# Rewriting the Vector engine's step counter (semaphore increment plus wait) as a closure in the two-layer recurrent kernel

A Trainium2 kernel in raw Bass, reviewed for correctness before it was run.

## The reference

~~~python
import numpy as np
import jax
import jax.numpy as jnp
def _softmax(x, axis=-1):
    return jax.nn.softmax(x, axis=axis)
def _gelu(x):
    return jax.nn.gelu(x, approximate=True)
def _silu(x):
    return jax.nn.silu(x)
def _sigmoid(x):
    return jax.nn.sigmoid(x)
def _layernorm(x, axis=-1, eps=1e-05):
    m = jnp.mean(x, axis=axis, keepdims=True)
    v = jnp.var(x, axis=axis, keepdims=True)
    return (x - m) / jnp.sqrt(v + eps)
def _scatter_add(tgt, idx, src, axis=0):
    return tgt.at[idx].add(src)
def _segment_sum(src, seg, n):
    return jax.ops.segment_sum(src, seg, n)
kernel_name = 'mk_recurrent_d2_jaxref_r8_a81fc7'
def setup_inputs(seed: int=0):
    np.random.seed(seed)
    _w = jnp.asarray
    def _L0_attn_setup():
        import jax, jax.numpy as jnp
        import numpy as np
        D = 128
        HS = 64
        H = D // HS
        B, T = (4, 256)
        EPS = 1e-05
        def _reference_tuple_inner(x, ln_g, ln_b, Wx, Ww, bw, Wk, Wv, Wr, Wo):
            Bb, Tt, C = x.shape
            nh, hs = (C // HS, HS)
            mu = x.mean(-1, keepdims=True)
            var = x.var(-1, keepdims=True)
            xn = (x - mu) / jnp.sqrt(var + EPS) * ln_g + ln_b
            w = jax.nn.sigmoid(xn @ Wx @ Ww + bw).reshape(Bb, Tt, nh, hs)
            k = (xn @ Wk).reshape(Bb, Tt, nh, hs)
            v = (xn @ Wv).reshape(Bb, Tt, nh, hs)
            r = jax.nn.sigmoid(xn @ Wr).reshape(Bb, Tt, nh, hs)
            def step(state, inp):
                kt, vt, wt, rt = inp
                state = (1.0 - wt)[..., None] * state + kt[..., None] * vt[..., None, :]
                out = jnp.einsum('bhd,bhde->bhe', rt, state)
                return (state, out)
            init = jnp.zeros((Bb, nh, hs, hs), x.dtype)
            tm = lambda a: jnp.moveaxis(a, 1, 0)
            state, outs = jax.lax.scan(step, init, (tm(k), tm(v), tm(w), tm(r)))
            y = jnp.moveaxis(outs, 0, 1).reshape(Bb, Tt, C) @ Wo
            return (y, state)
        key = jax.random.key(seed)
        ks = jax.random.split(key, 8)
        s = 1.0 / np.sqrt(D)
        mk = lambda k: jax.random.normal(k, (D, D), jnp.float32) * s
        return {'x': jax.random.normal(ks[0], (B, T, D), jnp.float32), 'ln_g': jnp.ones((D,), jnp.float32), 'ln_b': jnp.zeros((D,), jnp.float32), 'Wx': mk(ks[1]), 'Ww': mk(ks[2]), 'bw': jnp.zeros((D,), jnp.float32), 'Wk': mk(ks[3]), 'Wv': mk(ks[4]), 'Wr': mk(ks[5]), 'Wo': mk(ks[6])}
    _L0_attn_in = _L0_attn_setup()
    def _L0_ffn_setup():
        import jax, jax.numpy as jnp
        import numpy as np
        TOP_K = 2
        key = jax.random.key(seed)
        k1, k2, k3, k4 = jax.random.split(key, 4)
        B, S, D = (2, 256, 128)
        E, W = (8, 128)
        x = jax.random.normal(k1, (B, S, D), dtype=jnp.float32)
        router_w = jax.random.normal(k2, (E, D), dtype=jnp.float32) * 0.02
        w1 = jax.random.normal(k3, (D, E * W), dtype=jnp.float32) * 0.02
        w2 = jax.random.normal(k4, (E * W, D), dtype=jnp.float32) * 0.02
        return {'x': x, 'router_w': router_w, 'w1': w1, 'w2': w2}
    _L0_ffn_in = _L0_ffn_setup()
    def _L1_attn_setup():
        import jax, jax.numpy as jnp
        import numpy as np
        DIM = 128
        H = 16
        HD = DIM // H
        EPS_DENOM = 1e-06
        EPS_LN = 1e-05
        key = jax.random.key(seed)
        ks = jax.random.split(key, 8)
        B, N = (4, 512)
        s = 1.0 / np.sqrt(DIM)
        return {'x': jax.random.normal(ks[0], (B, N, DIM), dtype=jnp.float32), 'Wq': jax.random.normal(ks[1], (DIM, DIM), dtype=jnp.float32) * s, 'bq': jnp.zeros((DIM,), dtype=jnp.float32), 'Wk': jax.random.normal(ks[2], (DIM, DIM), dtype=jnp.float32) * s, 'bk': jnp.zeros((DIM,), dtype=jnp.float32), 'Wv': jax.random.normal(ks[3], (DIM, DIM), dtype=jnp.float32) * s, 'bv': jnp.zeros((DIM,), dtype=jnp.float32), 'gamma': jnp.ones((DIM,), dtype=jnp.float32), 'beta': jnp.zeros((DIM,), dtype=jnp.float32)}
    _L1_attn_in = _L1_attn_setup()
    def _L1_ffn_setup():
        import jax, jax.numpy as jnp
        import numpy as np
        DIM = 128
        def _reference_tuple_inner(x, W_r, W_k, W_v, mu_r, mu_k):
            B, T, C = x.shape
            x_prev = jnp.concatenate([jnp.zeros((B, 1, C), x.dtype), x[:, :-1, :]], axis=1)
            xr = mu_r * x + (1.0 - mu_r) * x_prev
            xk = mu_k * x + (1.0 - mu_k) * x_prev
            r = jax.nn.sigmoid(jnp.einsum('btc,dc->btd', xr, W_r))
            k = jnp.einsum('btc,dc->btd', xk, W_k)
            k_act = jnp.square(jax.nn.relu(k))
            out = r * jnp.einsum('btc,dc->btd', k_act, W_v)
            new_state = x[:, -1, :]
            return (out, new_state)
        key = jax.random.key(seed)
        ks = jax.random.split(key, 6)
        B, T, C = (8, 256, DIM)
        x = jax.random.normal(ks[0], (B, T, C), dtype=jnp.float32)
        s = 1.0 / np.sqrt(C)
        W_r = jax.random.uniform(ks[1], (C, C), jnp.float32, -s, s)
        W_k = jax.random.uniform(ks[2], (C, C), jnp.float32, -s, s)
        W_v = jax.random.uniform(ks[3], (C, C), jnp.float32, -s, s)
        mu_r = jax.random.uniform(ks[4], (C,), jnp.float32)
        mu_k = jax.random.uniform(ks[5], (C,), jnp.float32)
        return {'x': x, 'W_r': W_r, 'W_k': W_k, 'W_v': W_v, 'mu_r': mu_r, 'mu_k': mu_k}
    _L1_ffn_in = _L1_ffn_setup()
    _d = {'L0_attn_x': _L0_attn_in['x'], 'L0_attn_ln_g': _L0_attn_in['ln_g'], 'L0_attn_ln_b': _L0_attn_in['ln_b'], 'L0_attn_Wx': _L0_attn_in['Wx'], 'L0_attn_Ww': _L0_attn_in['Ww'], 'L0_attn_bw': _L0_attn_in['bw'], 'L0_attn_Wk': _L0_attn_in['Wk'], 'L0_attn_Wv': _L0_attn_in['Wv'], 'L0_attn_Wr': _L0_attn_in['Wr'], 'L0_attn_Wo': _L0_attn_in['Wo'], 'L0_ffn_router_w': _L0_ffn_in['router_w'], 'L0_ffn_w1': _L0_ffn_in['w1'], 'L0_ffn_w2': _L0_ffn_in['w2'], 'L1_attn_Wq': _L1_attn_in['Wq'], 'L1_attn_bq': _L1_attn_in['bq'], 'L1_attn_Wk': _L1_attn_in['Wk'], 'L1_attn_bk': _L1_attn_in['bk'], 'L1_attn_Wv': _L1_attn_in['Wv'], 'L1_attn_bv': _L1_attn_in['bv'], 'L1_attn_gamma': _L1_attn_in['gamma'], 'L1_attn_beta': _L1_attn_in['beta'], 'L1_ffn_W_r': _L1_ffn_in['W_r'], 'L1_ffn_W_k': _L1_ffn_in['W_k'], 'L1_ffn_W_v': _L1_ffn_in['W_v'], 'L1_ffn_mu_r': _L1_ffn_in['mu_r'], 'L1_ffn_mu_k': _L1_ffn_in['mu_k']}
    _x0 = _d['L0_attn_x']
    _d['L0_attn_x'] = jax.random.normal(jax.random.fold_in(jax.random.key(seed), 1), (32, 256, 128), dtype=_x0.dtype)
    del _x0
    return _d
def reference(L0_attn_x, L0_attn_ln_g, L0_attn_ln_b, L0_attn_Wx, L0_attn_Ww, L0_attn_bw, L0_attn_Wk, L0_attn_Wv, L0_attn_Wr, L0_attn_Wo, L0_ffn_router_w, L0_ffn_w1, L0_ffn_w2, L1_attn_Wq, L1_attn_bq, L1_attn_Wk, L1_attn_bk, L1_attn_Wv, L1_attn_bv, L1_attn_gamma, L1_attn_beta, L1_ffn_W_r, L1_ffn_W_k, L1_ffn_W_v, L1_ffn_mu_r, L1_ffn_mu_k):
    def _L0_attn_ref(x, ln_g, ln_b, Wx, Ww, bw, Wk, Wv, Wr, Wo):
        import jax, jax.numpy as jnp
        import numpy as np
        D = 128
        HS = 64
        H = D // HS
        B, T = (4, 256)
        EPS = 1e-05
        def _reference_tuple_inner(x, ln_g, ln_b, Wx, Ww, bw, Wk, Wv, Wr, Wo):
            Bb, Tt, C = x.shape
            nh, hs = (C // HS, HS)
            mu = x.mean(-1, keepdims=True)
            var = x.var(-1, keepdims=True)
            xn = (x - mu) / jnp.sqrt(var + EPS) * ln_g + ln_b
            w = jax.nn.sigmoid(xn @ Wx @ Ww + bw).reshape(Bb, Tt, nh, hs)
            k = (xn @ Wk).reshape(Bb, Tt, nh, hs)
            v = (xn @ Wv).reshape(Bb, Tt, nh, hs)
            r = jax.nn.sigmoid(xn @ Wr).reshape(Bb, Tt, nh, hs)
            def step(state, inp):
                kt, vt, wt, rt = inp
                state = (1.0 - wt)[..., None] * state + kt[..., None] * vt[..., None, :]
                out = jnp.einsum('bhd,bhde->bhe', rt, state)
                return (state, out)
            init = jnp.zeros((Bb, nh, hs, hs), x.dtype)
            tm = lambda a: jnp.moveaxis(a, 1, 0)
            state, outs = jax.lax.scan(step, init, (tm(k), tm(v), tm(w), tm(r)))
            y = jnp.moveaxis(outs, 0, 1).reshape(Bb, Tt, C) @ Wo
            return (y, state)
        return _reference_tuple_inner(x, ln_g, ln_b, Wx, Ww, bw, Wk, Wv, Wr, Wo)[0]
    def _L0_ffn_ref(x, router_w, w1, w2):
        import jax, jax.numpy as jnp
        import numpy as np
        TOP_K = 2
        B, S, D = x.shape
        E = router_w.shape[0]
        W = w1.shape[1] // E
        T = B * S
        xf = x.reshape(T, D)
        router_logits = jnp.einsum('td,ed->te', xf, router_w)
        router_probs = jax.nn.sigmoid(router_logits.astype(jnp.float32))
        top_w, sel = jax.lax.top_k(router_probs, TOP_K)
        top_w = top_w / (top_w.sum(axis=-1, keepdims=True) + 1e-20)
        top_w = top_w.astype(x.dtype)
        W1e = w1.reshape(D, E, W).transpose(1, 0, 2)
        W2e = w2.reshape(E, W, D)
        h = jnp.einsum('td,edw->etw', xf, W1e)
        a = jnp.square(jax.nn.relu(h))
        y = jnp.einsum('etw,ewd->etd', a, W2e)
        cw = jnp.zeros((T, E), dtype=x.dtype).at[jnp.arange(T)[:, None], sel].set(top_w)
        out = jnp.einsum('etd,te->td', y, cw)
        return out.reshape(B, S, D)
    def _L1_attn_ref(x, Wq, bq, Wk, bk, Wv, bv, gamma, beta):
        import jax, jax.numpy as jnp
        import numpy as np
        DIM = 128
        H = 16
        HD = DIM // H
        EPS_DENOM = 1e-06
        EPS_LN = 1e-05
        B, N, C = x.shape
        q = (x @ Wq.T + bq).reshape(B, N, H, HD)
        k = (x @ Wk.T + bk).reshape(B, N, H, HD)
        v = (x @ Wv.T + bv).reshape(B, N, H, HD)
        q = jax.nn.relu(q)
        k = jax.nn.relu(k)
        kv = jnp.einsum('bnhd,bnhp->bhdp', k, v)
        k_sum = k.sum(axis=1)
        denom = jnp.einsum('bnhd,bhd->bnh', q, k_sum)
        denom = jnp.maximum(denom, EPS_DENOM)[..., None]
        ctx = jnp.einsum('bnhd,bhdp->bnhp', q, kv)
        out = (ctx / denom).reshape(B, N, C)
        y = out + x
        mu = y.mean(axis=-1, keepdims=True)
        var = y.var(axis=-1, keepdims=True)
        return (y - mu) / jnp.sqrt(var + EPS_LN) * gamma + beta
    def _L1_ffn_ref(x, W_r, W_k, W_v, mu_r, mu_k):
        import jax, jax.numpy as jnp
        import numpy as np
        DIM = 128
        def _reference_tuple_inner(x, W_r, W_k, W_v, mu_r, mu_k):
            B, T, C = x.shape
            x_prev = jnp.concatenate([jnp.zeros((B, 1, C), x.dtype), x[:, :-1, :]], axis=1)
            xr = mu_r * x + (1.0 - mu_r) * x_prev
            xk = mu_k * x + (1.0 - mu_k) * x_prev
            r = jax.nn.sigmoid(jnp.einsum('btc,dc->btd', xr, W_r))
            k = jnp.einsum('btc,dc->btd', xk, W_k)
            k_act = jnp.square(jax.nn.relu(k))
            out = r * jnp.einsum('btc,dc->btd', k_act, W_v)
            new_state = x[:, -1, :]
            return (out, new_state)
        return _reference_tuple_inner(x, W_r, W_k, W_v, mu_r, mu_k)[0]
    x = L0_attn_x
    xn = _layernorm(x, axis=-1)
    s = _L0_attn_ref(xn, L0_attn_ln_g, L0_attn_ln_b, L0_attn_Wx, L0_attn_Ww, L0_attn_bw, L0_attn_Wk, L0_attn_Wv, L0_attn_Wr, L0_attn_Wo)
    g = _silu(_L0_ffn_ref(xn, L0_ffn_router_w, L0_ffn_w1, L0_ffn_w2))
    x = x + s * g
    xn = _layernorm(x, axis=-1)
    s = _L1_attn_ref(xn, L1_attn_Wq, L1_attn_bq, L1_attn_Wk, L1_attn_bk, L1_attn_Wv, L1_attn_bv, L1_attn_gamma, L1_attn_beta)
    g = _silu(_L1_ffn_ref(xn, L1_ffn_W_r, L1_ffn_W_k, L1_ffn_W_v, L1_ffn_mu_r, L1_ffn_mu_k))
    x = x + s * g
    return x
_drawn_inputs = setup_inputs
def setup_inputs(seed=0):
    import zlib
    import numpy as np
    out = dict(_drawn_inputs(seed))
    spreads = {'L0_attn_ln_g': (1.0, 0.6),
     'L0_attn_ln_b': (0.0, 0.8),
     'L0_attn_bw': (0.0, 0.8),
     'L1_attn_bq': (0.0, 0.8),
     'L1_attn_bk': (0.0, 0.8),
     'L1_attn_bv': (0.0, 0.8),
     'L1_attn_gamma': (1.0, 0.6),
     'L1_attn_beta': (0.0, 0.8)}
    factors = {'L0_attn_Wx': 8.0,
     'L0_attn_Ww': 8.0,
     'L0_attn_Wr': 5.067,
     'L1_attn_Wq': 8.0,
     'L1_attn_Wk': 8.0,
     'L1_attn_Wv': 8.0,
     'L1_ffn_W_r': 5.855,
     'L1_ffn_mu_r': 8.0}
    for name, (base, spread) in spreads.items():
        noise = np.random.default_rng([zlib.crc32(name.encode()), seed]).standard_normal(out[name].shape)
        drawn = base * np.exp(spread * noise) if base else spread * noise
        out[name] = jnp.asarray(drawn.astype(out[name].dtype))
    for name, factor in factors.items():
        out[name] = (out[name] * factor).astype(out[name].dtype)
    return out
~~~

## The kernel before

This version passed the check below.

Parts that the change does not touch are left out, as marked.

~~~python
from contextlib import ExitStack
import numpy as np
import concourse.bass as bass
from concourse import mybir
ALU = mybir.AluOpType
ACT = mybir.ActivationFunctionType
F32 = mybir.dt.float32
U32 = mybir.dt.uint32
P = 128
B, T = 32, 256
TILES = 4
G = TILES * P
SEQ = G // T
CH = T // P
LANES = 2
TURNS = B * T // (LANES * G)
NH, HS = 2, 64
LEVELS = 7
E, W = 8, 128
AH, AD = 16, 8
EPS = 1e-5
EPS_DENOM = 1e-6
FILLS = {
    "c0": ["xnT", "decay", "r", "vw_hi", "level0", "level2", "level4", "level6", "y"],
    "c1": ["znT", "k", "vw_lo", "route_diag", "level1", "level3", "level5", "level7"],
    "h": [f"h{e}" for e in range(E)] + ["q", "kv_hi", "ffn_r", "ffn_v", "ctx_hi"],
    "y": [f"y{e}" for e in range(E)] + ["xn1T", "kv_lo", "ffn_k", "kvm", "ctx_lo"],
}
WHERE = {name: (bank, n + 1) for bank, names in FILLS.items() for n, name in enumerate(names)}
COLUMNS = ["ln_g", "ln_b", "bw", "bq", "mu_r", "mu_k"]
ROWS = ["bkv", "gamma", "beta"]
STATS_AT, BIAS_AT, NORM_AT = 2, 4, 5
OUT_AT = 0
class Steps:
    def __init__(self, eng, signal, per):
        self.eng, self.signal, self.per, self.n = eng, signal, per, 0
    def __call__(self, i, ins):
        self.n = self.n % self.per + 1
        ins.then_inc(self.signal, 1)
        self.eng.wait_ge(self.signal, i * self.per + self.n)
def build(nc, x, w, out):
    x_tiles = x.rearrange("b (c p) d -> p (b c) d", p=P)
    out_tiles = out.rearrange("b (c p) d -> p (b c) d", p=P)
    with ExitStack() as ctx:
        def sb(name, shape, dt=F32):
            return ctx.enter_context(nc.sbuf_tensor(name, shape, dt))
        def lanes(name, shape, dt=F32):
            return [sb(f"{name}{g}", shape, dt) for g in range(LANES)]
        def sem(name):
            return ctx.enter_context(nc.semaphore(name))
        def sems(name):
            return [sem(f"{name}{g}") for g in range(LANES)]
        WT = {n: sb("w_" + n, list(w[n].shape)) for n in w if n not in COLUMNS + ROWS}
        COL = {n: sb("c_" + n, [P, 1]) for n in COLUMNS}
        ROW = {n: sb("r_" + n, [P, w[n].shape[1]]) for n in ROWS}
        neg_bw = sb("neg_bw", [P, 1])
        warm = sb("warm", [P, 1])
        w_decay = sb("w_decay", [P, P])
        w_vo = sb("w_vo", [P, NH * P])
        minus_half = sb("minus_half", [P, 2, TILES])
        x_in = lanes("x_in", [P, TILES, P])
        x_res = lanes("x_res", [P, TILES, P])
        stats = lanes("stats", [P, TILES, 6])
        mv = lanes("mv", [P, TILES, 2])
        ve = lanes("ve", [P, TILES])
        rs = lanes("rs", [P, TILES])
        stats_x = lanes("stats_x", [P, TILES, 6])
        mv_x = lanes("mv_x", [P, TILES, 2])
        ve_x = lanes("ve_x", [P, 2, TILES])
        inv_x = lanes("inv_x", [P, TILES])
        rs_x = lanes("rs_x", [P, 2, TILES])
        bias_x = lanes("bias_x", [P, TILES])
        weighted = [lanes(f"weighted{n}_", [P, TILES, P]) for n in range(2)]
        xn = lanes("xn", [P, TILES, P])
        zn = lanes("zn", [P, TILES, P])
        xnT = lanes("xnT", [P, G])
        znT = lanes("znT", [P, G])
        decay = lanes("decay", [P, G])
        r_sig = lanes("r_sig", [P, G])
        kF = lanes("kF", [P, G])
        rF = lanes("rF", [P, NH, G])
        rk = lanes("rk", [P, G])
        tot = [lanes(f"tot{l}_", [P, G >> l]) for l in range(1, LEVELS)]
        a_diag = lanes("a_diag", [P, TILES, NH, P])
        a_off = lanes("a_off", [P, SEQ, NH, P])
        vw = lanes("vw", [P, TILES, NH * P])
        probs = lanes("probs", [P, TILES, 16])
        top = lanes("top", [P, TILES, E])
        pick = lanes("pick", [P, TILES, E])
        rest = lanes("rest", [P, TILES, 16])
        den = lanes("den", [P, TILES])
        cw = lanes("cw", [P, TILES, E])
        u = lanes("u", [P, G])
        act_sq = lanes("act_sq", [P, G])
        moe = lanes("moe", [P, TILES, P])
        sig0 = lanes("sig0", [P, TILES, P])
        gate0 = lanes("gate0", [P, TILES, P])
        x1 = lanes("x1", [P, TILES, P])
        xn1 = lanes("xn1", [P, TILES, P])
        xn1T = lanes("xn1T", [P, SEQ, T + 1])
        diff = lanes("diff", [P, SEQ, T])
        xr = lanes("xr", [P, SEQ, T])
        xk = lanes("xk", [P, SEQ, T])
        qT = lanes("qT", [P, G])
        k_pre = lanes("k_pre", [P, TILES, P])
        k_tok = lanes("k_tok", [P, TILES, P])
        v_tok = lanes("v_tok", [P, TILES, P + 1])
        kvm = lanes("kvm", [P, SEQ, P + AH])
        rden = lanes("rden", [P, TILES, AH])
        dmax = lanes("dmax", [P, TILES, AH])
        att = lanes("att", [P, TILES, P])
        ysum = lanes("ysum", [P, TILES, P])
        centred = att
        s2 = lanes("s2", [P, TILES, P])
        gate1 = lanes("gate1", [P, TILES, P])
        r2 = lanes("r2", [P, TILES, P])
        ku = lanes("ku", [P, G])
        ksq = lanes("ksq", [P, G])
        f2 = lanes("f2", [P, TILES, P])
        sig1 = lanes("sig1", [P, TILES, P])
        o_out = lanes("o_out", [P, TILES, P])
        bank = {b: [ctx.enter_context(nc.psum_tensor(f"bank_{b}{g}", [P, 512], F32))
                    for g in range(LANES)] for b in FILLS}
        filled = {b: sems(f"filled_{b}") for b in FILLS}
        free = {b: sems(f"free_{b}") for b in FILLS}
        loaded = sem("loaded")
        prep_mm = sem("prep_mm")
        prep_done = sem("prep_done")
        memset_done = sem("memset_done")
        x_loaded = sems("x_loaded")
        res_loaded = sems("res_loaded")
        stored = sems("stored")
        dve_step, dve_front_step = sem("dve_step"), sem("dve_front_step")
        dve_passed = sem("dve_passed")
        names = ["act_sq", "bias0", "cw", "gate0", "gate1", "kF_level", "k_pre", "k_tok", "ksq", "moe", "mv0", "mv1", "mv2", "out", "probs", "rF0", "rF_level", "rk", "rstd0", "rstd1", "rstd2", "s2", "sig0", "sig1", "tot_level", "x1", "xk", "xn", "xn1", "xr", "zn"]
        done = {n: sems(n + "_done") for n in names}
        block = ctx.enter_context(nc.Block())
        def full(eng, i, g, name):
            b, k = WHERE[name]
            eng.wait_ge(filled[b][g], i * len(FILLS[b]) + k)
        def writable(eng, i, g, name):
            b, k = WHERE[name]
            eng.wait_ge(free[b][g], i * len(FILLS[b]) + k)
        def drained(eng, i, g, name):
            b, k = WHERE[name]
            eng.wait_ge(free[b][g], i * len(FILLS[b]) + k + 1)
        def stand_alone(eng):
            eng.sem_inc(dve_passed, 1)
        def fills(ins, g, name):
            ins.then_inc(filled[WHERE[name][0]][g], 1)
        def drains(ins, g, name):
            ins.then_inc(free[WHERE[name][0]][g], 1)
        def at(name, g):
            return bank[WHERE[name][0]][g]
        def ready(eng, i, g, name, k=1, per=1):
            eng.wait_ge(done[name][g], i * per + k)
        n_loads = len(w)
        @block.sync
# ... lines 159 to 199 left out
        def _(pe):
# ... lines 201 to 215 left out
            def product(i, g, name, weight, moving):
                writable(pe, i, g, name)
                fills(mm(at(name, g)[:], weight, moving, start=True, stop=True), g, name)
            def token_product(i, g, name, tokT, weight, tiles, step):
                writable(pe, i, g, name)
                n = weight.shape[1]
                for m, j in enumerate(tiles):
                    last = mm(at(name, g)[:, m * step:m * step + n], tokT[:, j * P:(j + 1) * P], weight,
                              start=True, stop=True)
                fills(last, g, name)
# ... lines 226 to 393 left out
        def _(act):
# ... lines 395 to 412 left out
                    act.wait_ge(filled[b][g], i * len(FILLS[b]) + k)
                af(act_sq[g][:], u[g][:], ACT.Square).then_inc(done["act_sq"][g], 1)
            both = range(LANES)
            def front_norm(i, g):
                ready(act, i, g, "bias0")
                for j in range(TILES):
                    last = af(xn[g][:, j, :], x_in[g][:, j, :], ACT.Identity, scale=rs_x[g][:, 0, j:j + 1],
                              bias=bias_x[g][:, j:j + 1])
                last.then_inc(done["xn"][g], 1)
                ready(act, i, g, "xn")
                for j in range(TILES):
                    last = af(zn[g][:, j, :], xn[g][:, j, :], ACT.Copy, scale=rs_x[g][:, 1, j:j + 1])
                last.then_inc(done["zn"][g], 1)
            def front_first(i):
                for g in both:
                    drain(i, g, "xnT", xnT[g][:], ACT.Copy)
                    drain(i, g, "znT", znT[g][:], ACT.Identity, bias=COL["ln_b"][:], scale=COL["ln_g"][:])
                for g in both:
                    drain(i, g, "decay", decay[g][:], ACT.Sigmoid, bias=neg_bw[:], scale=-1.0)
                    drain(i, g, "k", kF[g][:], ACT.Copy)
                for g in both:
                    drain(i, g, "r", r_sig[g][:], ACT.Sigmoid)
            def front_values(i):
                for g in both:
                    drain(i, g, "vw_lo", vw[g][:, 0:2, :].rearrange("p j n -> p (j n)"), ACT.Copy)
                    drain(i, g, "vw_hi", vw[g][:, 2:4, :].rearrange("p j n -> p (j n)"), ACT.Copy)
            def front_route(i):
                for g in both:
                    full(act, i, g, "route_diag")
                    af(probs[g][:, :, 0:E], at("route_diag", g)[:, 0:TILES * E].rearrange(
                        "p (j e) -> p j e", e=E), ACT.Sigmoid).then_inc(done["probs"][g], 1)
            def main(i, next_front):
                for e in range(E):
                    for g in both:
                        expert_act(i, g, e)
                    for g in both:
                        if e == NORM_AT + g and next_front:
                            front_norm(i + 1, g)
                for g in both:
                    drain(i, g, "level7", a_off[g][:].rearrange("p s h t -> p (s h t)"), ACT.Copy)
                for g in both:
                    ready(act, i, g, "moe", E - 1, E - 1)
                    af(sig0[g][:], moe[g][:], ACT.Sigmoid).then_inc(done["sig0"][g], 1)
            def tail_start(i):
                for g in both:
                    full(act, i, g, "xn1T")
                    for s in range(SEQ):
                        ins = af(xn1T[g][:, s, 1:], at("xn1T", g)[:, s * T:(s + 1) * T], ACT.Copy)
                    drains(ins, g, "xn1T")
                for g in both:
                    drain(i, g, "q", qT[g][:], ACT.Relu, bias=COL["bq"][:])
                for g in both:
                    for m in range(2):
                        ready(act, i, g, "k_pre", m + 1, 2)
                        af(k_tok[g][:, 2 * m:2 * m + 2, :], k_pre[g][:, 2 * m:2 * m + 2, :], ACT.Relu
                           ).then_inc(done["k_tok"][g], 1)
            def tail_ffn(i):
                for g in both:
                    drain(i, g, "ffn_k", ku[g][:], ACT.Relu)
                    drained(act, i, g, "ffn_k")
                    af(ksq[g][:], ku[g][:], ACT.Square).then_inc(done["ksq"][g], 1)
                    drain(i, g, "ffn_r", r2[g][:].rearrange("p j n -> p (j n)"), ACT.Sigmoid)
            def tail_end(i):
                for g in both:
                    drained(act, i, g, "ffn_v")
                    af(sig1[g][:], f2[g][:], ACT.Sigmoid).then_inc(done["sig1"][g], 1)
            for g in both:
                front_norm(0, g)
            front_first(0)
            front_values(0)
            front_route(0)
            def turn(i):
                main(i, True)
                front_first(i + 1)
                tail_start(i)
                front_values(i + 1)
                tail_ffn(i)
                front_route(i + 1)
                tail_end(i)
            turn(0)
            with act.Fori(1, TURNS - 1) as i:
                turn(i)
            main(TURNS - 1, False)
            tail_start(TURNS - 1)
            tail_ffn(TURNS - 1)
            tail_end(TURNS - 1)
        DVE_STEPS, DVE_FRONT_STEPS = LANES * 12, LANES * 9
        @block.vector
        def _(dve):
            tt, ts, stt = nc.vector.tensor_tensor, nc.vector.tensor_scalar, nc.vector.scalar_tensor_tensor
            for g in range(LANES):
                nc.vector.memset(rF[g][:], 0.0)
                nc.vector.memset(a_diag[g][:], 0.0)
                nc.vector.memset(xn1T[g][:], 0.0)
                nc.vector.memset(v_tok[g][:], 1.0)
                nc.vector.memset(probs[g][:], -1.0)
                nc.vector.memset(pick[g][:], -1.0)
            nc.vector.memset(minus_half[:], -0.5).then_inc(memset_done, 1)
            dve.wait_ge(memset_done, 1)
            dve.wait_ge(loaded, 16 * n_loads)
            dve.wait_ge(prep_done, 4)
            for g in range(LANES):
                for b in FILLS:
                    dve.sem_inc(free[b][g], 1)
                dve.sem_inc(stored[g], 16)
            step = Steps(dve, dve_step, DVE_STEPS)
            front_step = Steps(dve, dve_front_step, DVE_FRONT_STEPS)
            def moments(i, g, src, st, out, passed_on):
                for j in range(TILES):
                    last = nc.vector.bn_stats(st[g][:, j, :], src[:, j, :])
                passed_on(i, last)
                stand_alone(dve)
                for j in range(TILES):
                    last = nc.vector.bn_aggr(out[g][:, j, :], st[g][:, j, :])
                passed_on(i, last)
            def tail_moments(i, g, src, name):
                moments(i, g, src, stats, mv, step)
                ts(ve[g][:], mv[g][:, :, 1], EPS, None, ALU.add).then_inc(done[name][g], 1)
            def normalise(i, g, o, src, mean, scale, name):
                for j in range(TILES):
                    last = ts(o[:, j, :], src[:, j, :], mean[:, j:j + 1], scale[:, j:j + 1],
                              ALU.subtract, ALU.mult)
                last.then_inc(done[name][g], 1)
            def level_scores(i, g, l):
                half = 1 << l
                full(dve, i, g, f"level{l}")
                drained(dve, i, g, f"level{l - 1}" if l else "route_diag")
                o = a_diag[g][:].rearrange("p j h (n two k) -> p (j h) n two k", two=2, k=half)[:, :, :, 1, :]
                ps = at(f"level{l}", g)[:].rearrange("p (m n k) -> p m n k", m=TILES * NH, k=half)
                m = WT["level_mask"][:, l * HS:(l + 1) * HS].bitcast(U32).rearrange(
                    "p (n k) -> p n k", k=half).unsqueeze(1).to_broadcast([P, TILES * NH, HS // half, half])
                stand_alone(dve)
                ins = nc.vector.copy_predicated(o, m, ps)
                drains(ins, g, f"level{l}")
            def grow_r(i, g, l):
                half = 1 << l
                full(dve, i, g, f"level{l}")
                if l:
                    ready(dve, i, g, "tot_level", l, LEVELS - 1)
                    dve.wait_ge(done["rF_level"][g], i * LEVELS + l)
                t = decay[g] if l == 0 else tot[l - 1][g]
                right = rF[g][:].rearrange("p h (n two k) -> p h n two k", two=2, k=half)[:, :, :, 1, :]
                left_tot = t[:].rearrange("p (n two) -> p n two", two=2)[:, :, 0:1]
                left_tot = left_tot.unsqueeze(1).to_broadcast([P, NH, G // (2 * half), half])
                tt(right, right, left_tot, ALU.mult).then_inc(done["rF_level"][g], 1)
            def weigh(i, g, e):
                full(dve, i, g, f"y{e}")
                if e > 2:
                    ready(dve, i, g, "moe", e - 2, E - 1)
                o = weighted[e % 2][g] if e else moe[g]
                drains(tt(o[:], at(f"y{e}", g)[:].rearrange("p (j n) -> p j n", j=TILES),
                          cw[g][:, :, e:e + 1].to_broadcast([P, TILES, P]), ALU.mult), g, f"y{e}")
            def route(i, g):
                ready(dve, i, g, "probs")
                stand_alone(dve)
                for j in range(TILES):
                    last = nc.vector.max(top[g][:, j, :], probs[g][:, j, 0:E])
                front_step(i, last)
                nc.vector.tensor_copy(pick[g][:, :, 0:2], top[g][:, :, 0:2])
                front_step(i, tt(den[g][:], top[g][:, :, 0], top[g][:, :, 1], ALU.add))
                ts(den[g][:], den[g][:], 1e-20, None, ALU.add)
                for j in range(TILES):
                    last = nc.vector.match_replace(rest[g][:, j, :], pick[g][:, j, :], probs[g][:, j, :], 0.0)
                front_step(i, last)
                nc.vector.reciprocal(den[g][:], den[g][:])
                front_step(i, tt(cw[g][:], probs[g][:, :, 0:E], rest[g][:, :, 0:E], ALU.subtract))
                tt(cw[g][:], cw[g][:], den[g][:].unsqueeze(2).to_broadcast([P, TILES, E]), ALU.mult
                   ).then_inc(done["cw"][g], 1)
                ready(dve, i, g, "cw")
            both = range(LANES)
            def front_stats(i, g):
                dve.wait_ge(x_loaded[g], 16 * i + 16)
                moments(i, g, x_in[g], stats_x, mv_x, front_step)
                var = mv_x[g][:, :, 1]
                front_step(i, ts(ve_x[g][:, 0, :], var, EPS, None, ALU.add))
                front_step(i, nc.vector.reciprocal(inv_x[g][:], ve_x[g][:, 0, :]))
                front_step(i, tt(inv_x[g][:], inv_x[g][:], var, ALU.mult))
                ts(ve_x[g][:, 1, :], inv_x[g][:], EPS, None, ALU.add).then_inc(done["mv0"][g], 1)
            def front_bias(i, g):
                ready(dve, i, g, "rstd0")
                stt(bias_x[g][:], mv_x[g][:, :, 0], -1.0, rs_x[g][:, 0, :], ALU.mult, ALU.mult
                    ).then_inc(done["bias0"][g], 1)
            def front_r(i):
                for g in both:
                    drained(dve, i, g, "r")
                    drained(dve, i, g, "decay")
                    for h in range(NH):
                        rows = slice(h * HS, (h + 1) * HS)
                        last = tt(rF[g][rows, h, :], r_sig[g][rows, :], decay[g][rows, :], ALU.mult)
                    last.then_inc(done["rF0"][g], 1)
            def front_diag(i):
                for g in both:
                    full(dve, i, g, "route_diag")
                    ready(dve, i, g, "probs")
                    d = at("route_diag", g)[:, 64:64 + TILES * NH].unsqueeze(2).to_broadcast([P, TILES * NH, P])
                    m = WT["ident"][:].bitcast(U32).unsqueeze(1).to_broadcast([P, TILES * NH, P])
                    stand_alone(dve)
                    ins = nc.vector.copy_predicated(a_diag[g][:].rearrange("p j h t -> p (j h) t"), m, d)
                    drains(ins, g, "route_diag")
            def front_route(i):
                for g in both:
                    route(i, g)
            def start(i):
                for g in both:
                    ready(dve, i, g, "rF0")
                    grow_r(i, g, 0)
                    level_scores(i, g, 0)
            def main(i, next_front, last_out=True):
                for n in range(E):
                    for g in both:
                        if 0 < n < LEVELS:
                            grow_r(i, g, n)
# ... lines 625 to 627 left out
                    for g in both:
                        if last_out and n == OUT_AT + g:
                            tail_out(i - 1, g)
                        if next_front and n == STATS_AT + g:
                            front_stats(i + 1, g)
                        if next_front and n == BIAS_AT + g:
                            front_bias(i + 1, g)
            def tail_x1(i):
# ... lines 636 to 646 left out
            def tail_xn1(i):
                for g in both:
                    ready(dve, i, g, "rstd1")
                    normalise(i, g, xn1[g], x1[g], mv[g][:, :, 0], rs[g][:], "xn1")
            def tail_shift(i, g):
                drained(dve, i, g, "xn1T")
                prev = xn1T[g][:, :, 0:T]
                step(i, tt(diff[g][:], xn1T[g][:, :, 1:], prev, ALU.subtract))
                stt(xk[g][:], diff[g][:], COL["mu_k"][:], prev, ALU.mult, ALU.add
                    ).then_inc(done["xk"][g], 1)
                stt(xr[g][:], diff[g][:], COL["mu_r"][:], prev, ALU.mult, ALU.add
                    ).then_inc(done["xr"][g], 1)
            def tail_kv(i, g):
                for m, name in enumerate(("kv_lo", "kv_hi")):
                    full(dve, i, g, name)
                    ps = at(name, g)[:].rearrange("p (j n) -> p j n", n=2 * P)
                    js = slice(2 * m, 2 * m + 2)
                    tt(k_pre[g][:, js, :], ps[:, :, 0:P],
                       ROW["bkv"][:, 0:P].unsqueeze(1).to_broadcast([P, 2, P]), ALU.add
                       ).then_inc(done["k_pre"][g], 1)
                    drains(tt(v_tok[g][:, js, 0:P], ps[:, :, P:2 * P],
                              ROW["bkv"][:, P:2 * P].unsqueeze(1).to_broadcast([P, 2, P]), ALU.add),
                           g, name)
            def tail_kvm(i):
                for g in both:
                    full(dve, i, g, "kvm")
                    ps = at("kvm", g)[:].rearrange("p (s n) -> p s n", n=256)
                    tt(kvm[g][:, :, 0:P], ps[:, :, 0:P],
                       WT["block_mask"][:].unsqueeze(1).to_broadcast([P, SEQ, P]), ALU.mult)
                    drains(tt(kvm[g][:, :, P:], ps[:, :, P:P + 1].to_broadcast([P, SEQ, AH]),
                              WT["head_mask"][:].unsqueeze(1).to_broadcast([P, SEQ, AH]), ALU.mult), g, "kvm")
            def tail_f2(i):
                for g in both:
                    full(dve, i, g, "ffn_v")
                    drained(dve, i, g, "ffn_r")
                    drains(tt(f2[g][:].rearrange("p j n -> p (j n)"), at("ffn_v", g)[:],
                              r2[g][:].rearrange("p j n -> p (j n)"), ALU.mult), g, "ffn_v")
            def tail_ctx(i):
                for g in both:
                    for m, name in enumerate(("ctx_lo", "ctx_hi")):
                        js = slice(2 * m, 2 * m + 2)
                        full(dve, i, g, name)
                        ps = at(name, g)[:].rearrange("p (j n) -> p j n", n=256)
                        step(i, ts(dmax[g][:, js, :], ps[:, :, P:P + AH], EPS_DENOM, None, ALU.max))
                        step(i, nc.vector.reciprocal(rden[g][:, js, :], dmax[g][:, js, :]))
                        drains(tt(att[g][:, js, :].rearrange("p j (h d) -> p j h d", d=AD),
                                  ps[:, :, 0:P].rearrange("p j (h d) -> p j h d", d=AD),
                                  rden[g][:, js, :].unsqueeze(3).to_broadcast([P, 2, AH, AD]), ALU.mult),
                               g, name)
            def tail_sum(i):
                for g in both:
                    drained(dve, i, g, "ctx_lo")
                    drained(dve, i, g, "ctx_hi")
                    step(i, tt(ysum[g][:], att[g][:], xn1[g][:], ALU.add))
                    tail_moments(i, g, ysum[g], "mv2")
            def tail_out(i, g):
                ready(dve, i, g, "rstd2")
                for j in range(TILES):
                    last = stt(centred[g][:, j, :], ysum[g][:, j, :], mv[g][:, j, 0:1], ROW["gamma"][:],
                               ALU.subtract, ALU.mult)
                step(i, last)
                for j in range(TILES):
                    last = stt(s2[g][:, j, :], centred[g][:, j, :], rs[g][:, j:j + 1], ROW["beta"][:],
                               ALU.mult, ALU.add)
                step(i, last)
                ready(dve, i, g, "gate1")
                tt(s2[g][:], s2[g][:], gate1[g][:], ALU.mult).then_inc(done["s2"][g], 1)
            for g in both:
                front_stats(0, g)
            for g in both:
                front_bias(0, g)
            front_r(0)
            front_diag(0)
            start(0)
            front_route(0)
            def turn(i, last_out=True):
                main(i, True, last_out)
                tail_x1(i)
                tail_xn1(i)
                for g in both:
                    tail_shift(i, g)
                    tail_kv(i, g)
                front_r(i + 1)
                front_diag(i + 1)
                tail_kvm(i)
                start(i + 1)
                tail_f2(i)
                tail_ctx(i)
                front_route(i + 1)
                tail_sum(i)
            turn(0, last_out=False)
            with dve.Fori(1, TURNS - 1) as i:
                turn(i)
            main(TURNS - 1, False)
            tail_x1(TURNS - 1)
            tail_xn1(TURNS - 1)
            for g in both:
                tail_shift(TURNS - 1, g)
                tail_kv(TURNS - 1, g)
            tail_kvm(TURNS - 1)
            tail_f2(TURNS - 1)
            tail_ctx(TURNS - 1)
            tail_sum(TURNS - 1)
            for g in both:
                tail_out(TURNS - 1, g)
            assert step.n == step.per and front_step.n == front_step.per
        @block.gpsimd
        def _(pool):
            tt = nc.gpsimd.tensor_tensor
            pool.wait_ge(memset_done, 1)
            pool.wait_ge(loaded, 16 * n_loads)
            def rstd(i, g, moments, name):
                ready(pool, i, g, moments)
                tt(rs[g][:], ve[g][:], minus_half[:, 0, :], ALU.pow).then_inc(done[name][g], 1)
            def front_rstd(i, g):
                ready(pool, i, g, "mv0")
                tt(rs_x[g][:], ve_x[g][:], minus_half[:], ALU.pow).then_inc(done["rstd0"][g], 1)
            def grow_k(i, g, l):
                half = 1 << l
                t = decay[g] if l == 0 else tot[l - 1][g]
                pair = t[:].rearrange("p (n two) -> p n two", two=2)
                if l:
                    ready(pool, i, g, "tot_level", l, LEVELS - 1)
                if l < LEVELS - 1:
                    tt(tot[l][g][:], pair[:, :, 0], pair[:, :, 1], ALU.mult).then_inc(done["tot_level"][g], 1)
                full(pool, i, g, f"level{l}")
                if l:
                    ready(pool, i, g, "kF_level", l, LEVELS)
                left = kF[g][:].rearrange("p (n two k) -> p n two k", two=2, k=half)[:, :, 0, :]
                tt(left, left, pair[:, :, 1:2].to_broadcast([P, G // (2 * half), half]), ALU.mult
                   ).then_inc(done["kF_level"][g], 1)
            def add_expert(i, g, e):
                drained(pool, i, g, f"y{e}")
                if e > 1:
                    ready(pool, i, g, "moe", e - 1, E - 1)
                tt(moe[g][:], moe[g][:], weighted[e % 2][g][:], ALU.add).then_inc(done["moe"][g], 1)
            both = range(LANES)
            def front_rk(i):
                for g in both:
                    drained(pool, i, g, "r")
                    drained(pool, i, g, "k")
                    tt(rk[g][:], r_sig[g][:], kF[g][:], ALU.mult).then_inc(done["rk"][g], 1)
            def start(i):
                for g in both:
                    drained(pool, i, g, "decay")
                    grow_k(i, g, 0)
            def main(i, next_front, last_out=True):
                for n in range(E):
                    for g in both:
                        if 0 < n < LEVELS:
                            grow_k(i, g, n)
                    for g in both:
                        if n:
                            add_expert(i, g, n)
                    for g in both:
                        if last_out and n == OUT_AT + g + 1:
                            add_residual(i - 1, g)
                        if next_front and n == STATS_AT + g:
                            front_rstd(i + 1, g)
            def tail_gate(i):
                for g in both:
                    ready(pool, i, g, "sig0")
                    tt(gate0[g][:], moe[g][:], sig0[g][:], ALU.mult).then_inc(done["gate0"][g], 1)
                for g in both:
                    rstd(i, g, "mv1", "rstd1")
            def tail_gate1(i):
                for g in both:
                    ready(pool, i, g, "sig1")
                    tt(gate1[g][:], sig1[g][:], f2[g][:], ALU.mult).then_inc(done["gate1"][g], 1)
                for g in both:
                    rstd(i, g, "mv2", "rstd2")
            def add_residual(i, g):
                ready(pool, i, g, "s2")
                pool.wait_ge(stored[g], 16 * i + 16)
                tt(o_out[g][:], s2[g][:], x1[g][:], ALU.add).then_inc(done["out"][g], 1)
            for g in both:
                front_rstd(0, g)
            front_rk(0)
            start(0)
            def turn(i, last_out=True):
                main(i, True, last_out)
                tail_gate(i)
                front_rk(i + 1)
                start(i + 1)
                tail_gate1(i)
            turn(0, last_out=False)
            with pool.Fori(1, TURNS - 1) as i:
                turn(i)
            main(TURNS - 1, False)
            tail_gate(TURNS - 1)
            tail_gate1(TURNS - 1)
            for g in both:
                add_residual(TURNS - 1, g)
def layout(inputs):
    f = np.float32
    a = {n: np.asarray(v) for n, v in inputs.items()}
    t = np.arange(P)
    masks = []
    for l in range(LEVELS):
        q = t[(t >> l) & 1 == 1]
        same = (t[:, None] >> (l + 1)) == (q[None, :] >> (l + 1))
        masks.append((same & ((t[:, None] >> l) & 1 == 0)).astype(f))
    return {
        "WxT": a["L0_attn_Wx"].T, "Ww": a["L0_attn_Ww"], "WvT0": a["L0_attn_Wv"].T, "Wo": a["L0_attn_Wo"],
        "Wk0": a["L0_attn_Wk"], "Wr0": a["L0_attn_Wr"],
        "routerT": a["L0_ffn_router_w"].T, "w1": a["L0_ffn_w1"],
        "w2": a["L0_ffn_w2"].reshape(E, W, P).transpose(1, 0, 2),
        "WqT": a["L1_attn_Wq"].T,
        "WkvT": np.concatenate([a["L1_attn_Wk"].T, a["L1_attn_Wv"].T], axis=1),
        "fWrT": a["L1_ffn_W_r"].T, "fWkT": a["L1_ffn_W_k"].T, "fWvT": a["L1_ffn_W_v"].T,
        "ln_g": a["L0_attn_ln_g"][:, None], "ln_b": a["L0_attn_ln_b"][:, None],
# ... lines 858 to 866 left out
def kernel(**inputs):
# ... lines 868 to 873 left out
    dram = {n: nc.dram_tensor(n, a.shape, F32, kind="ExternalInput").ap() for n, a in arrays.items()}
    out = nc.dram_tensor("out", (B, T, P), F32, kind="ExternalOutput").ap()
    build(nc, dram["x"], {n[3:]: v for n, v in dram.items() if n != "x"}, out)
    r = _run(nc, [arrays], core_ids=[0])
    return r.results[0]["out"]
~~~

## The change

The Vector engine passes results from one of its own instructions to the next through two counting semaphores, `dve_step` and `dve_front_step`. A small helper attaches the increment to an instruction and then waits for the matching count in the current turn. The change replaces the callable class that kept this count with a function, `passing`, that returns the stepping closure and its counter cell. The final assertion that each counter ends on a whole turn now reads the cells and the two constants.

~~~diff
--- before.py
+++ after.py
@@ -30,15 +30,15 @@
 COLUMNS = ["ln_g", "ln_b", "bw", "bq", "mu_r", "mu_k"]
 ROWS = ["bkv", "gamma", "beta"]
 STATS_AT, BIAS_AT, NORM_AT = 2, 4, 5
 OUT_AT = 0
-class Steps:
-    def __init__(self, eng, signal, per):
-        self.eng, self.signal, self.per, self.n = eng, signal, per, 0
-    def __call__(self, i, ins):
-        self.n = self.n % self.per + 1
-        ins.then_inc(self.signal, 1)
-        self.eng.wait_ge(self.signal, i * self.per + self.n)
+def passing(eng, signal, per):
+    n = [0]
+    def step(i, ins):
+        n[0] = n[0] % per + 1
+        ins.then_inc(signal, 1)
+        eng.wait_ge(signal, i * per + n[0])
+    return step, n
 def build(nc, x, w, out):
     x_tiles = x.rearrange("b (c p) d -> p (b c) d", p=P)
     out_tiles = out.rearrange("b (c p) d -> p (b c) d", p=P)
     with ExitStack() as ctx:
@@ -514,10 +514,10 @@
             for g in range(LANES):
                 for b in FILLS:
                     dve.sem_inc(free[b][g], 1)
                 dve.sem_inc(stored[g], 16)
-            step = Steps(dve, dve_step, DVE_STEPS)
-            front_step = Steps(dve, dve_front_step, DVE_FRONT_STEPS)
+            step, steps = passing(dve, dve_step, DVE_STEPS)
+            front_step, front_steps = passing(dve, dve_front_step, DVE_FRONT_STEPS)
             def moments(i, g, src, st, out, passed_on):
                 for j in range(TILES):
                     last = nc.vector.bn_stats(st[g][:, j, :], src[:, j, :])
                 passed_on(i, last)
@@ -748,9 +748,9 @@
             tail_ctx(TURNS - 1)
             tail_sum(TURNS - 1)
             for g in both:
                 tail_out(TURNS - 1, g)
-            assert step.n == step.per and front_step.n == front_step.per
+            assert steps[0] == DVE_STEPS and front_steps[0] == DVE_FRONT_STEPS
         @block.gpsimd
         def _(pool):
             tt = nc.gpsimd.tensor_tensor
             pool.wait_ge(memset_done, 1)
~~~

## The check

The check is the build for the chip, then a run in the instruction-level simulator with its race detector on. The run must end, and the outputs must be finite and agree with the reference within bounds. The ways it can end:

A. it passes
B. a data race: two accesses to the same memory (SBUF, PSUM or DRAM) that nothing orders, a PSUM bank conflict among them
C. a semaphore race: a wait that different increments can meet, or an increment or clear that is not ordered with a wait and can change what the wait sees
D. deadlock or hang: instructions wait on each other for ever, whether the build finds the cycle, the simulator stops, or the run times out
E. NaN or inf turns up in an output or on the way
F. wrong values: finite, but they differ from the reference by more than the check allows
G. a read of memory that was never written or still holds another tile's data, or an access out of bounds
H. the build refuses the kernel: no space, an operand or instruction that the hardware rules do not allow, or a check of the builder such as low-precision accumulation
I. the chip stops the program with an error

## The review, before the run

The diff touches only `Steps`, its two constructions and the closing assertion. The question is whether the emitted instruction stream changes, and whether any Python name breaks.

**Counter semantics.** The old call did `self.n = self.n % self.per + 1`, then `then_inc(signal, 1)`, then `wait_ge(signal, i * per + n)`. The new `step` does the same in the same order. `n` is a list mutated in place, so no `nonlocal` is needed. Each call of `passing` makes its own `n`, so the two counters do not share state. Both are created inside the vector block, as before, and start at 0.

**dve_step counts.** `DVE_STEPS` is 2 × 12 = 24. Per lane:
- `tail_moments` gives 2, called for `mv2` and, in omitted lines, presumably for `mv1`: 4.
- `tail_shift` gives 1.
- `tail_ctx` gives 2 × 2 = 4.
- `tail_sum` itself gives 1.
- `tail_out` gives 2.

The total is 12. `TURNS` is 8. Turn 0 skips `tail_out` and ends at n = 20. In turn 1, `tail_out(i - 1, g)` takes 21 to 24 with index 0, and the rest of the turn waits for 25 to 44. The `Fori` body is traced once, with n = 20 on entry and on exit, so its constants hold for trips 1 to 6. The last part waits for 165 to 168, then 169 to 188, then 189 to 192. That is 8 × 24, and the cell ends at 24.

**dve_front_step counts.** Per lane, `front_stats` gives 5 (two in `moments`, three after) and `route` gives 4. That is 18 for both lanes. The prologue ends at 18. Each turn adds 18 under index `i + 1`, and turn 6 ends at 144. The last `main(TURNS - 1, False)` adds none, so the cell ends at 18.

**Order on the engine.** The Trainium skill's VectorE page says the pipeline drain does not make a read after write on the same engine safe, so these waits carry correctness. Each is still placed right after the instruction it covers. In `step(i, tt(...))` the argument emits the instruction before the increment is attached, as before. In the code shown, only the Vector engine raises the two semaphores, and each wait follows its own increment. No wait can be met by another engine or stay unmet.

**Callers.** `moments(..., passed_on)` receives either `step` or `front_step` and calls `passed_on(i, last)`. A closure serves as well as the instance did. `i` may be a loop value, and `i * per + n[0]` is the same expression with plain integers.

**Names.** `step.n` and `step.per` would now fail on a function. The only shown use was the assertion, which now reads `steps[0]` and `front_steps[0]`. The `step` parameter of `token_product` is local to the tensor block. `n` in `main`'s loop is a separate local. No other semaphore is shaped for a `Steps` object: only `dve_step` and `dve_front_step` are declared for this. No shown code reuses `steps`, `front_steps` or `passing`.

**Everything else.** Bank fills and frees through `WHERE`, the `done` counters, buffers reused across turns, DMA waits, masks, dtypes and numerics are unchanged from the version that passed. Initial memsets such as `probs` and `pick` are untouched. PSUM use and SBUF allocation are unchanged, since no tensor or semaphore is added.

**Least trust.** The weakest place is the omitted code, chiefly `tail_x1`: a stray `Steps(...)` or `.n` there would raise a Python error at build. The old assertion passed with 24 steps, which fits `tail_x1` making only ordinary `step` calls through `tail_moments`. The diff would also have needed another hunk for any further attribute use.

Chances: A 97%, B 0.5%, C 0.5%, D 0.5%, E 0.1%, F 0.4%, G 0.2%, H 0.7%, I 0.1%.

Forecast: A.

## The result

The version passed the check.

## Why

The version passes because the new helper emits the same instructions, increments and wait values as the class it replaces, and the earlier version passed this check.

**Same increment, same wait.** The old body was `self.n = self.n % self.per + 1`, `ins.then_inc(self.signal, 1)` and a `wait_ge` on `i * self.per + self.n`. The new one is `n[0] = n[0] % per + 1`, `ins.then_inc(signal, 1)` and `eng.wait_ge(signal, i * per + n[0])`, in the same order. `n[0]` is read as an integer at each call, so later steps do not alter a wait already emitted. With a plain integer `n` and no `nonlocal`, the first call would have raised a Python error.

**Two separate counters.** `n = [0]` runs inside `passing`, so each call makes its own cell. One shared cell would have failed the closing assertion at build, since it cannot be both 24 and 18; without that assertion it would have hung the kernel. The prologue's 18 front steps leave it at 18, and the ten front steps of `front_stats` in turn 0 then take 1 to 10. The first step on `dve_step` would take 11 and wait for 11 after a single increment.

**Wait values across the loop.** `TURNS` is 8 and `DVE_STEPS` is 24. Turn 0 skips `tail_out` and stops at 20, taking two steps per lane for the part of `tail_x1` that is left out. In each later turn, `tail_out(i - 1, g)` takes 21 to 24 under the previous index, and the rest takes 1 to 20 under the current one.

The traced `Fori` body therefore starts and ends with the cell at 20, and its constants fit every trip. The last turn waits for 165 to 168, then 169 to 188, then 189 to 192, which is 8 × 24. For `dve_front_step`, each lane takes five in `front_stats` and four in `route`, so each set is 18 and the cell returns to 18. Setting the cell back to zero at each turn would have broken the pairing of `tail_out` with index `i - 1`.

**What the waits protect.** The Trainium skill's page "VectorE: DVE Perf Modes" says the pipeline drain does not make a read after write on the same engine safe. The wait after `nc.vector.reciprocal(rden[g][:, js, :], dmax[g][:, js, :])`, for example, must stand before the multiply that reads `rden`. In `step(i, tt(...))` the argument is evaluated first, so the increment still rides on the producing instruction. Without the `wait_ge`, that read after write would have had nothing to order it.

**Names.** `step` is now a function without `n` or `per`, and the closing assertion reads `steps[0]` and `front_steps[0]` instead. Keeping `step.n` there would have stopped the build with a Python error.

The pass shows that no reached line among those left out needs `Steps` or its attributes. The closing assertion does not by itself confirm the two steps per lane in `tail_x1`: it sees a remainder only, and that count is inferred. The mutants named here were not run.

## On a chip

The simulator pass does not show a run on the chip, and none is shown. By the code, the Vector engine's `then_inc` and `wait_ge` pairs are unchanged, so the change itself should add no new risk there; timing and values on silicon stay open.

## The review in hindsight

The forecast of A was right. The step that decided it was comparing the two bodies line by line and then asking whether the counters could share state: "Each call of `passing` makes its own `n`, so the two counters do not share state." Counting the trips, with the cell at 20 on entry and exit of the `Fori` body, closed the hang suspicion for the counts it used.

It put least trust in the omitted `tail_x1`, which was reasonable, and the pass answers the worry about a stray `.n` there. One link was softer than it sounded. "The old assertion passed with 24 steps" treats the assertion as a count, but the cell wraps, so the assertion checks only a remainder. The forecast did not depend on this, because both helpers wrap in the same way.

## What to carry to other kernels

When a helper that emits semaphore increments and waits is rewritten, compare the emitted sequence first: which instruction carries the increment, when the wait value is computed, and whether each counter has its own state. Then count the value on entry and exit of a body that is traced once for many trips, since its constants must fit all of them. Search for every use of the old object's attributes, closing assertions included. Keep each wait between producer and consumer on the Vector engine, because the drain between its instructions does not order a read after a write.
